# A change to a kernel

A Trainium2 kernel in raw Bass. Each change is traced through the code before it is run; then its result is given, and at the end why.

## The inputs

From the reference program:

~~~python
kernel_name = 'mk_adj_seq_d1_adj_r2_39fcec'
_drawn_inputs = setup_inputs
def setup_inputs(seed: int=0):
    np.random.seed(seed)
    _w = jnp.asarray
    def _rec_inputs():
        import jax
        import jax.numpy as jnp
        _gk = jax.random.key(seed)
        x = 0.0003765 + 1 * jax.random.normal(jax.random.fold_in(_gk, 1), (64, 128, 256), jnp.float32)
        _w = (1.0 + jnp.arange(128, dtype=jnp.float32)) ** (-0.5)
        _w = _w / _w.mean()
        _pij = jnp.clip(0.0625 * _w[:, None] * _w[None, :], 0.0, 1.0)
        _a = jax.random.uniform(jax.random.fold_in(_gk, 2), (64, 128, 128)) < _pij
        adj = _a.astype(jnp.int32)
        return (x, adj)
    x, adj = _rec_inputs()
    def _L0_gnn_setup():
        import jax, jax.numpy as jnp
        import numpy as np
        B, N, H, D = (8, 512, 256, 4)
        EPS = 1e-08
        LN_EPS = 1e-05
        def _linear(x, W, b):
            return x @ W.T + b
        key = jax.random.key(seed)
        ks = jax.random.split(key, 20)
        inp = {'adj': jax.random.randint(ks[0], (B, N, N), 0, D + 1, dtype=jnp.int32), 'relative_pos': jax.random.randint(ks[1], (B, N, N), 0, 16, dtype=jnp.int32), 'hid': jax.random.normal(ks[2], (B, N, H), dtype=jnp.float32), 'Wd': jax.random.normal(ks[3], (H, D * H), dtype=jnp.float32) * (1.0 / np.sqrt(D * H)), 'bd': jnp.zeros((H,), jnp.float32)}
        s = 1.0 / np.sqrt(H)
        for i, nm in enumerate(['ri', 'rh', 'zi', 'zh', 'ni', 'nh']):
            inp['W' + nm] = jax.random.normal(ks[4 + i], (H, H), dtype=jnp.float32) * s
            inp['b' + nm] = jnp.zeros((H,), jnp.float32)
        inp['gamma'] = jnp.ones((H,), jnp.float32)
        inp['beta'] = jnp.zeros((H,), jnp.float32)
        return inp
    _L0_gnn_all = _L0_gnn_setup()
    _L0_gnn_in = {k: v for k, v in _L0_gnn_all.items() if k in ('Wd', 'bd', 'Wri', 'bri', 'Wrh', 'brh', 'Wzi', 'bzi', 'Wzh', 'bzh', 'Wni', 'bni', 'Wnh', 'bnh', 'gamma', 'beta')}
    del _L0_gnn_all
    return {'x': x, 'adj': adj, 'L0_gnn_Wd': _L0_gnn_in['Wd'], 'L0_gnn_bd': _L0_gnn_in['bd'], 'L0_gnn_Wri': _L0_gnn_in['Wri'], 'L0_gnn_bri': _L0_gnn_in['bri'], 'L0_gnn_Wrh': _L0_gnn_in['Wrh'], 'L0_gnn_brh': _L0_gnn_in['brh'], 'L0_gnn_Wzi': _L0_gnn_in['Wzi'], 'L0_gnn_bzi': _L0_gnn_in['bzi'], 'L0_gnn_Wzh': _L0_gnn_in['Wzh'], 'L0_gnn_bzh': _L0_gnn_in['bzh'], 'L0_gnn_Wni': _L0_gnn_in['Wni'], 'L0_gnn_bni': _L0_gnn_in['bni'], 'L0_gnn_Wnh': _L0_gnn_in['Wnh'], 'L0_gnn_bnh': _L0_gnn_in['bnh'], 'L0_gnn_gamma': _L0_gnn_in['gamma'], 'L0_gnn_beta': _L0_gnn_in['beta']}
def setup_inputs(seed=0):
    import zlib
    import numpy as np
    out = dict(_drawn_inputs(seed))
    spreads = {'L0_gnn_bd': (0.0, 0.1),
     'L0_gnn_bri': (0.0, 0.66),
     'L0_gnn_brh': (0.0, 0.615),
     'L0_gnn_bzi': (0.0, 0.1),
     'L0_gnn_bzh': (0.0, 0.1),
     'L0_gnn_bni': (0.0, 0.1),
     'L0_gnn_bnh': (0.0, 0.1),
     'L0_gnn_gamma': (1.0, 0.2),
     'L0_gnn_beta': (0.0, 0.1)}
    factors = {'L0_gnn_Wri': 2.797}
    for name, (base, spread) in spreads.items():
        noise = np.random.default_rng([zlib.crc32(name.encode()), seed]).standard_normal(out[name].shape)
        drawn = base * np.exp(spread * noise) if base else spread * noise
        out[name] = jnp.asarray(drawn.astype(out[name].dtype))
    for name, factor in factors.items():
        out[name] = (out[name] * factor).astype(out[name].dtype)
    return out
~~~

## The kernel

This version passes the check below. Parts that the changes do not touch are left out, as marked.

~~~python
import concourse.bass as bass
from concourse import mybir
from contextlib import ExitStack
GRAPHS, N, H, D = 64, 128, 256, 4
EPS, LN_EPS = 1e-8, 1e-5
HC = H // 128
PAIRS = GRAPHS // 2
LAG_GATES = 2
LAG_MIX = LAG_GATES + 1
LAG_NORM = LAG_MIX + 1
STEPS = PAIRS + LAG_NORM
XRING = 4
BODY = XRING
HEAD = 2
# ... lines 15 to 17 left out
ODD, EVEN = 1, 0
GATE = 3 * 128
A21, A22, A11, A12, S1, S3, S2, S4 = range(8)
B11, B21, B22, T1, T2, T3, T4, B12 = range(8)
# ... lines 22 to 26 left out
def gnn_kernel(nc, x, xT, adjT, wdT, wgT, bd, vectors, out):
# ... lines 28 to 30 left out
    with ctx:
# ... lines 32 to 35 left out
        def sem(name):
            return ctx.enter_context(nc.semaphore(name))
# ... lines 38 to 47 left out
        vec_rows = sb("vec_rows", [128, 4 * H])
        gamma_rows, beta_rows = slice(2 * H, 3 * H), slice(3 * H, 4 * H)
# ... lines 50 to 79 left out
        c_sb = later(1024, 4).rearrange("p (g j f) -> p g j f", g=2, j=2)
        rz_sb = later(3072, 2).rearrange("p (g j f) -> p g j f", g=2, j=2)
# ... lines 82 to 90 left out
        end_out = sides(scratch[:, 1536:2048])
# ... lines 92 to 96 left out
        end_rstd = sb("end_rstd", [128, 2])
        half_bias = sb("half_bias", [128, 512])
        more_vec = x_rows[:, 0, :, :].rearrange("p g f -> p (g f)")
        y_bank = [bank("y_bank0"), bank("y_bank1")]
# ... lines 101 to 105 left out
        mix = bank("mix")
# ... lines 107 to 109 left out
        end_n, end_d, end_mix = sides(alpha[:, :]), sides(gamma[:, :]), (y_bank[0][:, 0:H], t_bank[:, 0:H])
# ... lines 111 to 125 left out
        wx_sum = sem("wx_sum")
# ... lines 127 to 139 left out
        xsum_ready = sem("xsum_ready")
        xshi1_ready = sem("xshi1_ready")
        xslo1_ready = sem("xslo1_ready")
        masks_ready = sem("masks_ready")
# ... lines 144 to 149 left out
        ylo_ready = [sem("ylo0_ready"), sem("ylo1_ready")]
        p_first = sem("p_first")
        p_scaled = sem("p_scaled")
        p_done = sem("p_done")
# ... lines 154 to 174 left out
        c11_ready = sem("c11_ready")
        c12_ready = sem("c12_ready")
        c21_ready = sem("c21_ready")
        c22_ready = sem("c22_ready")
        rz_ready = sem("rz_ready")
        rn_ready = sem("rn_ready")
        pre_ready = sem("pre_ready")
        tanh_ready = sem("tanh_ready")
        from_ready = sem("from_ready")
        zpart_ready = sem("zpart_ready")
        mix_ready = sem("mix_ready")
# ... lines 186 to 189 left out
        scaled_ready = sem("scaled_ready")
# ... lines 191 to 201 left out
        end_mix_ready = sem("end_mix_ready")
        end_stats_ready = sem("end_stats_ready")
        end_mv_ready = sem("end_mv_ready")
# ... lines 205 to 212 stand in the diff
        def run_steps(eng, step):
            for i in range(HEAD, FIRST):
# ... lines 215 to 220 left out
        def has_pair(k):
            return 0 <= k < PAIRS
# ... lines 223 to 230 left out
        def load_wd(eng, b, c):
            eng.dma_start(wd_f[:, c, half(b)], wdT[:, c, half(b)]).then_inc(wd_loaded[b * HC + c], 16)
        @block.sync
        def _(sp):
            def load_x(k, index):
                sp.dma_start(x_f[:, k % 2, 0:4, :], xT[index].rearrange("p (b n) -> p b n", b=4))\
                    .then_inc(x_loaded[k % 2], 16)
            def load_adj(k, index):
                sp.dma_start(adj_in[:, k % 2, :], adjT[index]).then_inc(adj_loaded[k % 2], 16)
# ... lines 240 to 247 stand in the diff
                sp.dma_start(dst[:, 0:PLAIN, :], src[:, 0:PLAIN, :]).then_inc(signal, 16)
                sp.dma_start(dst[:, B12, :], src[:, PLAIN, :]).then_inc(signal, 16)
            load_gates(0, wx_f, wx_loaded)
            load_adj(1, 1)
            sp.wait_ge(xlo0_ready, 1)
            load_x(2, 2)
            sp.dma_start(bd_rows[:, :], bd.partition_broadcast(128)).then_inc(bd_loaded, 16)
            load_gates(1, wo_f, wo_loaded)
            sp.dma_start(vec_rows[:, :], vectors[0:4 * H].partition_broadcast(128)).then_inc(vec_loaded, 16)
            sp.dma_start(half_bias[:, :], vectors[4 * H:6 * H].partition_broadcast(128)).then_inc(vec_loaded, 16)
# ... lines 258 to 268 stand in the diff
                    load_x(i, up(i + 2))
                    sp.wait_ge(masks_ready, up(D * (i + 1), D))
                    load_adj(i, up(i + 2))
                k = i - LAG_GATES
                if has_pair(k):
                    if k == 0:
                        sp.wait_ge(half_bias_ready, 1)
                    if k >= 2:
                        sp.wait_ge(from_ready, up(k - 1))
                    sp.dma_start(x_rows[:, k % 2, :, :], x[up(k)].rearrange("p (g f) -> p g f", g=2))\
                        .then_inc(rows_loaded[k % 2], 16)
                j = i - LAG_NORM
                if has_pair(j):
                    sp.wait_ge(result_ready, up(2 * j + 2, 2))
                    sp.dma_start(out[up(j)].rearrange("p (g f) -> p g f", g=2), normed[:, j % 2, :, :])\
                        .then_inc(stored[j % 2], 16)
            def rows(k):
                sp.wait_ge(from_ready, k - 1)
                sp.dma_start(x_rows[:, k % 2, :, :], x[k].rearrange("p (g f) -> p g f", g=2))\
                    .then_inc(rows_loaded[k % 2], 16)
            def store(j):
                sp.dma_start(out[j].rearrange("p (g f) -> p g f", g=2), normed[:, j % 2, :, :]).then_inc(stored[j % 2], 16)
            def tail():
                rows(PAIRS - 2)
                sp.wait_ge(result_ready, 2 * (PAIRS - 3))
# ... lines 294 to 307 left out
        def _(pe):
# ... lines 309 to 522 left out
            def tail():
# ... lines 524 to 541 left out
                product(gamma, S1, T1).then_inc(p5_done, 1)
                pe.wait_ge(beta_seeded, PAIRS - 1)
                product(alpha, S2, T2).then_inc(p6_done, 1)
                pe.wait_ge(out_ready, 2 * PAIRS)
                transposes()
                product(beta, A12, B21).then_inc(p2_done, 1)
                pe.wait_ge(u2_ready, PAIRS - 2)
                product(alpha, S3, T3).then_inc(p7_done, 1)
                pe.wait_ge(wx_ready, WBLOCKS)
                pe.wait_ge(wo_ready, WBLOCKS)
                from_x((ODD, 0))
                pe.wait_ge(u3_ready, PAIRS - 2)
                product(alpha, A22, T4).then_inc(p4_done, 1)
                pe.wait_ge(c22_ready, PAIRS - 1)
                product(gamma, S4, B22).then_inc(p3_done, 1)
                pe.wait_ge(olo_ready, PAIRS)
                from_o((ODD, 0))
                from_x((ODD, 1))
                from_o((ODD, 1))
# ... lines 561 to 564 left out
                from_o((EVEN, 1))
            head()
            run_steps(pe, step)
# ... lines 568 to 573 stand in the diff
            nc.scalar.activation(x_hi[:, 0, 0:4, :], x_f[:, 0, 0:4, :], ACT.Copy).then_inc(xhi0_ready, 1)
            for b in range(2):
                for c in range(HC):
                    act.wait_ge(wd_loaded[b * HC + c], 16)
                    nc.scalar.activation(wd_hi[:, c, half(b)], wd_f[:, c, half(b)], ACT.Copy)\
                        .then_inc(wd_hi_ready, 1)
            def weights_x(w):
                if w in PLAIN_BLOCKS:
                    act.wait_ge(wx_loaded, 32)
                else:
                    act.wait_ge(wx_sum, 4)
                nc.scalar.activation(wx_hi[:, w, :], wx_f[:, w, :], ACT.Copy).then_inc(wx_hi_ready, 1)
            def weights_o(w):
                if w in PLAIN_BLOCKS:
                    act.wait_ge(wo_loaded, 32)
                else:
                    act.wait_ge(wo_sum, 4)
                nc.scalar.activation(wo_hi[:, w, :], wo_f[:, w, :], ACT.Copy).then_inc(wo_hi_ready, 1)
            def head():
                def y_high(k, g, b):
                    act.wait_ge(y_done[b], 2 * k + g + 1)
                    nc.scalar.activation(y_hi[:, g, half(b)], y_bank[b][:, :], ACT.Copy).then_inc(yhi_ready[b], 1)
                def scale(k, g):
                    act.wait_ge(p_first, 2 * k + g + 1)
                    act.wait_ge(ratio_ready, k + 1)
                    for b in range(2):
                        nc.scalar.activation(p_bank[:, b * H:(b + 1) * H], p_bank[:, b * H:(b + 1) * H], ACT.Copy,
                                             scale=ratio[:, k % 2, g, b:b + 1]).then_inc(p_scaled, 1)
                y_high(0, 0, 0)
                act.wait_ge(x_loaded[1], 16)
                nc.scalar.activation(x_hi[:, 1, 0:4, :], x_f[:, 1, 0:4, :], ACT.Copy).then_inc(xhi0_ready, 1)
                y_high(0, 0, 1)
                weights_x(B11)
                y_high(0, 1, 0)
# ... lines 608 to 636 stand in the diff
                q, m = i - LAG_GATES, i - LAG_MIX
                def y_high(g, b):
                    if has_pair(i):
                        act.wait_ge(y_done[b], up(2 * i + g + 1, 2))
                        nc.scalar.activation(y_hi[:, g, half(b)], y_bank[b][:, :], ACT.Copy)\
                            .then_inc(yhi_ready[b], 1)
                def scale(k, g):
                    act.wait_ge(p_first, up(2 * k + g + 1, 2))
                    act.wait_ge(ratio_ready, up(k + 1))
                    for b in range(2):
                        nc.scalar.activation(p_bank[:, b * H:(b + 1) * H], p_bank[:, b * H:(b + 1) * H], ACT.Copy,
                                             scale=ratio[:, k % 2, g, b:b + 1]).then_inc(p_scaled, 1)
                if i == HEAD:
# ... lines 650 to 656 stand in the diff
                    if q == 1:
                        act.wait_ge(bias_ready, 1)
                    nc.scalar.activation(gamma[:, :], bias_step[:, :], ACT.Copy).then_inc(gamma_loaded, 1)
                    y_high(0, 0)
                if q >= 1:
                    act.wait_ge(p1_done, up(q + 1))
                    act.wait_ge(c11_ready, up(q))
                    nc.scalar.activation(beta[:, :], alpha[:, :], ACT.Copy).then_inc(beta_seeded, 1)
                if has_pair(m):
                    act.wait_ge(c11_ready, up(m + 1))
                    act.wait_ge(c21_ready, up(m + 1))
                    act.wait_ge(c22_ready, up(m + 1))
                    act.wait_ge(c12_ready, up(m + 1))
                    if m >= 1:
                        act.wait_ge(zpart_ready, up(m))
                        act.wait_ge(rn_ready, up(m))
                    else:
                        act.wait_ge(wx_ready, WBLOCKS)
                    nc.scalar.activation(rz_sb[:, :, :, :], c_sb[:, :, :, 128:GATE], ACT.Sigmoid).then_inc(rz_ready, 1)
                if has_pair(i + 1):
                    k = i + 1
                    act.wait_ge(xsum_ready, up(3 * k, 3))
                    if k >= XRING:
                        act.wait_ge(p3_done, up(i - 2))
                    nc.scalar.activation(x_hi[:, k % XRING, :, :], x_f[:, k % 2, :, :], ACT.Copy).then_inc(xhi_ready, 1)
# ... lines 682 to 749 left out
            def tail():
# ... lines 751 to 753 left out
                def sigmoid(k):
                    for ready in (c11_ready, c21_ready, c22_ready, c12_ready):
                        act.wait_ge(ready, k + 1)
                    act.wait_ge(zpart_ready, k)
                    act.wait_ge(rn_ready, k)
                    nc.scalar.activation(rz_sb[:, :, :, :], c_sb[:, :, :, 128:GATE], ACT.Sigmoid).then_inc(rz_ready, 1)
# ... lines 760 to 768 left out
                def scale_norm(k):
# ... lines 770 to 772 left out
                    for g in range(2):
                        nc.scalar.activation(normed[:, k % 2, g, :], mix[:, g * H:(g + 1) * H], ACT.Copy,
                                             scale=rstd[:, g:g + 1]).then_inc(late_scaled, 1)
# ... lines 776 to 784 left out
                for b in range(2):
                    nc.scalar.activation(p_bank[:, b * H:(b + 1) * H], p_bank[:, b * H:(b + 1) * H], ACT.Copy,
                                         scale=ratio[:, last % 2, 1, b:b + 1]).then_inc(p_scaled, 1)
                act.wait_ge(c12_ready, last - 1)
                nc.scalar.activation(gamma[:, :], bias_step[:, :], ACT.Copy).then_inc(gamma_loaded, 1)
                act.wait_ge(p1_done, last)
                act.wait_ge(c11_ready, last - 1)
                nc.scalar.activation(beta[:, :], alpha[:, :], ACT.Copy).then_inc(beta_seeded, 1)
                sigmoid(last - 2)
                act.wait_ge(ylo_ready[0], 2 * PAIRS)
                seed((ODD, 0), vec_rows[:, 0:512])
                act.wait_ge(p6_done, last)
                act.wait_ge(c12_ready, last - 1)
                nc.scalar.activation(u2_sb[:, :], alpha[:, :], ACT.Copy).then_inc(u2_ready, 1)
# ... lines 799 to 806 left out
                act.wait_ge(p7_done, last)
                act.wait_ge(c22_ready, last - 1)
# ... lines 809 to 822 stand in the diff
                tanh(last - 1)
                act.wait_ge(c21_ready, last)
                end_tanh(ODD, 2)
                act.wait_ge(x_gates_done, 1)
                nc.scalar.activation(end_nh, beta[:, 0:128], ACT.Copy).then_inc(end_nh_ready, 1)
                scale_norm(last - 2)
                end_gate((EVEN, 0), end_r_ready)
# ... lines 830 to 838 stand in the diff
        @block.vector
        def _(dve):
            def make_masks(k, place):
                dve.wait_ge(adj_loaded[k % 2], place)
                for d in range(D):
                    nc.vector.tensor_scalar(*label_masks(k, d)).then_inc(masks_ready, 1)
            def weights_sums():
                dve.wait_ge(wx_loaded, 32)
                nc.vector.tensor_tensor(wx_f[:, T1, :], wx_f[:, B12, :], wx_f[:, B11, :], ALU.subtract).then_inc(wx_sum, 1)
                nc.vector.tensor_tensor(wx_f[:, T3, :], wx_f[:, B12, :], wx_f[:, B22, :], ALU.subtract).then_inc(wx_sum, 1)
                dve.wait_ge(wx_sum, 2)
                nc.vector.tensor_tensor(wx_f[:, T2, :], wx_f[:, B22, :], wx_f[:, T1, :], ALU.subtract).then_inc(wx_sum, 1)
                dve.wait_ge(wx_sum, 3)
                nc.vector.tensor_tensor(wx_f[:, T4, :], wx_f[:, B21, :], wx_f[:, T2, :], ALU.subtract).then_inc(wx_sum, 1)
            def weights_x(w):
                dve.wait_ge(wx_hi_ready, ASKED.index(w) + 1)
                nc.vector.tensor_tensor(*split_lo(wx_lo[:, w, :], wx_f[:, w, :], wx_hi[:, w, :])).then_inc(wx_ready, 1)
            def head():
                def y_low(k, g, b):
                    dve.wait_ge(yhi_ready[b], 2 * k + g + 1)
                    nc.vector.tensor_tensor(*split_lo(y_lo[:, g, half(b)], y_bank[b][:, :], y_hi[:, g, half(b)]))\
                        .then_inc(ylo_ready[b], 1)
# ... lines 861 to 865 left out
                def invert(k):
                    dve.wait_ge(count_done, k + 1)
                    nc.vector.tensor_scalar(counts[:, k, :, :], t_bank[:, 0:2 * D].rearrange("p (g d) -> p g d", g=2),
                                            EPS, None, ALU.add).then_inc(counts_ready, 1)
                    dve.wait_ge(counts_ready, k + 1)
                    nc.vector.reciprocal(rcount[:, k, :, :], counts[:, k, :, :]).then_inc(rcount_ready, 1)
                    dve.wait_ge(rcount_ready, k + 1)
                    nc.vector.tensor_tensor(ratio[:, k, :, :], rcount[:, k, :, 0:4:2], counts[:, k, :, 1:4:2], ALU.mult)\
                        .then_inc(ratio_ready, 1)
                def sum_labels(k, g):
                    dve.wait_ge(p_done, 2 * k + g + 1)
                    if k >= 1:
                        dve.wait_ge(t_done, k)
                    nc.vector.scalar_tensor_tensor(out_rows[:, g, :], p_bank[:, 0:H], rcount[:, k, g, 1:2],
                                                   bd_rows[:, :], ALU.mult, ALU.add).then_inc(half_ready, 1)
                    dve.wait_ge(half_ready, 2 * k + g + 1)
                    nc.vector.scalar_tensor_tensor(out_rows[:, g, :], p_bank[:, H:2 * H], rcount[:, k, g, 3:4],
                                                   out_rows[:, g, :], ALU.mult, ALU.add).then_inc(out_ready, 1)
# ... lines 884 to 887 left out
                make_masks(0, 16)
                weights_d(1)
                weights_d(2)
                weights_d(3)
# ... lines 892 to 911 stand in the diff
                    .then_inc(half_bias_ready, 1)
                blocks = t_bank[:, :].rearrange("p (b n) -> p b n", b=4)
# ... lines 914 to 916 left out
                    .then_inc(osum_ready, 4)
                nc.vector.tensor_tensor(*split_lo(o_lo[:, 0, 3, :], blocks[:, 0, :], o_hi[:, 0, 3, :])).then_inc(olo_ready, 1)
# ... lines 919 to 926 stand in the diff
                    if has_pair(i):
                        dve.wait_ge(yhi_ready[b], up(2 * i + g + 1, 2))
                        nc.vector.tensor_tensor(*split_lo(y_lo[:, g, half(b)], y_bank[b][:, :], y_hi[:, g, half(b)]))\
                            .then_inc(ylo_ready[b], 1)
                def sum_labels(k, g):
                    dve.wait_ge(p_done, up(2 * k + g + 1, 2))
                    if k >= 1:
                        dve.wait_ge(t_done, up(k))
                    nc.vector.scalar_tensor_tensor(out_rows[:, g, :], p_bank[:, 0:H], rcount[:, k % 2, g, 1:2],
                                                   bd_rows[:, :], ALU.mult, ALU.add).then_inc(half_ready, 1)
                    dve.wait_ge(half_ready, up(2 * k + g + 1, 2))
                    nc.vector.scalar_tensor_tensor(out_rows[:, g, :], p_bank[:, H:2 * H], rcount[:, k % 2, g, 3:4],
                                                   out_rows[:, g, :], ALU.mult, ALU.add).then_inc(out_ready, 1)
                def count_add(k):
# ... lines 941 to 943 left out
                    nc.vector.tensor_scalar(counts[:, k % 2, :, :], t_bank[:, 0:2 * D].rearrange("p (g d) -> p g d", g=2),
                                            EPS, None, ALU.add).then_inc(counts_ready, 1)
# ... lines 946 to 963 left out
                def next_masks():
                    dve.wait_ge(p_done, up(2 * i, 2))
                    make_masks(i + 1, up(16 * ((i + 1) // 2 + 1), 8))
# ... lines 967 to 971 left out
                if i > HEAD:
                    count_add(i)
                if has_pair(j):
                    norm_centre(0)
                if i > HEAD:
                    count_invert(i)
                if has_pair(j):
                    norm_centre(1)
                if i > HEAD:
                    count_ratio(i)
                if has_pair(j):
# ... lines 983 to 985 left out
                    for g in range(2):
                        dve.wait_ge(scaled_ready, up(2 * j + g + 1, 2))
                        nc.vector.scalar_tensor_tensor(normed[:, j % 2, g, :], mix[:, g * H:(g + 1) * H],
# ... lines 989 to 995 stand in the diff
                    count_add(i)
                    count_invert(i)
                    count_ratio(i)
                sum_labels(i - 1, 1)
# ... lines 1000 to 1006 stand in the diff
                        dve.wait_ge(pre_ready, up(m))
                        dve.wait_ge(result_ready, up(2 * m, 2))
                    nc.vector.tensor_tensor(mix[:, :].rearrange("p (g j f) -> p g j f", g=2, j=2),
                                            c_sb[:, :, :, 0:128],
                                            rz_sb[:, :, 0, :].rearrange("p g (j f) -> p g j f", j=2), ALU.mult)\
                        .then_inc(rn_ready, 1)
                    dve.wait_ge(rn_ready, up(m + 1))
                    if m >= 1:
                        dve.wait_ge(tanh_ready, up(m))
                    nc.vector.tensor_tensor(pre_n[:, :].rearrange("p (g j f) -> p g j f", g=2, j=2),
                                            mix[:, :].rearrange("p (g j f) -> p g j f", g=2, j=2),
                                            c_sb[:, :, :, GATE:512], ALU.add).then_inc(pre_ready, 1)
                y_low(0, 1)
                if has_pair(i - 1):
# ... lines 1021 to 1024 left out
                    nc.vector.tensor_tensor(o_sums[:, S1 - 3, :], o_sums[:, A21, :], blocks[:, A22, :], ALU.add)\
# ... lines 1026 to 1036 left out
                                            ALU.subtract).then_inc(osum_ready, 1)
                if has_pair(m):
                    dve.wait_ge(zpart_ready, up(m + 1))
# ... lines 1040 to 1048 stand in the diff
                    if q >= 1:
                        dve.wait_ge(pre_ready, up(q))
                        dve.wait_ge(rz_ready, up(q))
                    nc.vector.tensor_tensor(c_sb[:, 0, 1, :], gamma[:, :], u3_sb[:, :], ALU.add).then_inc(c22_ready, 1)
                if has_pair(i):
                    sum_labels(i, 0)
                if has_pair(m):
                    norm_stats(0)
                y_low(1, 1)
                if has_pair(m):
                    norm_stats(1)
# ... lines 1060 to 1067 stand in the diff
                    if q >= 1:
                        dve.wait_ge(pre_ready, up(q))
                        dve.wait_ge(rz_ready, up(q))
                    nc.vector.tensor_tensor(c_sb[:, 1, 1, :], gamma[:, :], u2_sb[:, :], ALU.add).then_inc(c12_ready, 1)
            def tail():
                last = PAIRS - 1
                def centre(k, g):
                    dve.wait_ge(mv_ready, 2 * k + 2)
                    nc.vector.scalar_tensor_tensor(mix[:, g * H:(g + 1) * H], mix[:, g * H:(g + 1) * H],
                                                   mean_var[:, g, 0:1], vec_rows[:, gamma_rows],
                                                   ALU.subtract, ALU.mult).then_inc(scaled_ready, 1)
                def normal(k):
                    dve.wait_ge(rstd_ready, k + 1)
                    dve.wait_ge(stored[k % 2], 16 * (k // 2))
                    for g in range(2):
                        dve.wait_ge(scaled_ready, 2 * k + g + 1)
                        nc.vector.scalar_tensor_tensor(normed[:, k % 2, g, :], mix[:, g * H:(g + 1) * H],
# ... lines 1085 to 1091 stand in the diff
                                            rz_sb[:, :, 0, :].rearrange("p g (j f) -> p g j f", j=2), ALU.mult)\
                        .then_inc(rn_ready, 1)
                    dve.wait_ge(rn_ready, k + 1)
                    dve.wait_ge(tanh_ready, k)
                    nc.vector.tensor_tensor(four(pre_n[:, :]), four(place[:, :]), c_sb[:, :, :, GATE:512], ALU.add)\
                        .then_inc(pre_ready, 1)
                def mixed(k):
                    dve.wait_ge(zpart_ready, k + 1)
                    dve.wait_ge(pre_ready, k + 1)
                    nc.vector.tensor_tensor(mix[:, :], z_part[:, :], n_sb[:, :], ALU.add).then_inc(mix_ready, 1)
                def moments(k):
                    dve.wait_ge(mix_ready, k + 1)
                    dve.wait_ge(mv_ready, 2 * k)
                    for g in range(2):
                        nc.vector.bn_stats(stats[:, g, :], mix[:, g * H:(g + 1) * H]).then_inc(stats_ready[g], 1)
# ... lines 1107 to 1113 left out
                def end_sum(g, j, n):
                    dve.wait_ge(gates_done[g, j], 1)
                    dve.wait_ge(end_rn_ready, n)
                    nc.vector.tensor_tensor(end_pre[:, g, j * 128:(j + 1) * 128], gate_bank[g, j][:, GATE:512],
                                            end_rn[:, g, j * 128:(j + 1) * 128], ALU.add).then_inc(end_pre_ready, 1)
                def end_mixed(g, n):
# ... lines 1120 to 1128 left out
                    nc.vector.tensor_tensor(end_mix[g], end_part[:, g, :], end_n[:, g, :], ALU.add)\
                        .then_inc(end_mix_ready, 1)
                def end_stats_of(g, n):
                    dve.wait_ge(end_mix_ready, n)
                    nc.vector.bn_stats(end_stats[:, g, :], end_mix[g]).then_inc(end_stats_ready, 1)
# ... lines 1134 to 1136 left out
                def end_centre(g, n):
                    dve.wait_ge(end_mv_ready, n)
                    nc.vector.scalar_tensor_tensor(end_mix[g], end_mix[g], end_mv[:, g, 0:1],
                                                   vec_rows[:, gamma_rows], ALU.subtract, ALU.mult).then_inc(end_centred, 1)
                def end_normal(g, n):
                    dve.wait_ge(end_centred, n)
                    dve.wait_ge(end_rstd_ready, n)
                    nc.vector.scalar_tensor_tensor(end_out[:, g, :], end_mix[g], end_rstd[:, g:g + 1],
# ... lines 1145 to 1151 stand in the diff
                                               bd_rows[:, :], ALU.mult, ALU.add).then_inc(half_ready, 1)
# ... lines 1153 to 1160 stand in the diff
                nc.vector.tensor_tensor(*split_lo(o_lo[:, last % 2, 0:3, :], blocks[:, 1:4, :], o_hi[:, last % 2, 0:3, :]))
                nc.vector.tensor_tensor(*split_lo(o_lo[:, last % 2, 3, :], blocks[:, 0, :], o_hi[:, last % 2, 3, :]))\
                    .then_inc(olo_ready, 1)
                dve.wait_ge(p5_done, last)
# ... lines 1165 to 1170 stand in the diff
                nc.vector.tensor_tensor(c_sb[:, ODD, 1, :], gamma[:, :], u2_sb[:, :], ALU.add).then_inc(c12_ready, 1)
                moments(last - 2)
                dve.wait_ge(c12_ready, last)
                hidden(last - 1, gamma)
                dve.wait_ge(t_done, PAIRS)
                end_hidden(ODD, 0, 1, y_bank[0][:, 0:128])
                end_sum(ODD, 0, 1)
                dve.wait_ge(end_z_ready, 1)
                end_hidden(ODD, 1, 1, y_bank[1][:, 0:128])
                end_sum(ODD, 1, 2)
# ... lines 1181 to 1184 left out
                end_mixed(ODD, 1)
                dve.wait_ge(late_scaled, 2)
                mixed(last - 1)
                end_stats_of(ODD, 1)
# ... lines 1189 to 1193 left out
                end_mean(ODD, 1)
                end_centre(ODD, 1)
                centre(last - 1, 0)
                centre(last - 1, 1)
                end_mixed(EVEN, 2)
# ... lines 1199 to 1204 stand in the diff
            tail()
        @block.gpsimd
        def _(pool):
# ... lines 1208 to 1210 left out
            load_wd(pool, 0, 1)
            nc.gpsimd.memset(ones_bf[:, :], 1.0)
            nc.gpsimd.memset(ln_eps[:, :], LN_EPS)
# ... lines 1214 to 1220 stand in the diff
                    pool.wait_ge(xslo1_ready, 1)
# ... lines 1222 to 1232 stand in the diff
                nc.gpsimd.tensor_tensor(*split_lo(wo_lo[:, w, :], wo_f[:, w, :], wo_hi[:, w, :])).then_inc(wo_ready, 1)
            def head():
                same = lambda n, k=1: n
# ... lines 1236 to 1255 stand in the diff
                        .then_inc(wo_sum, 1)
                    pool.wait_ge(wo_sum, 2)
                    nc.gpsimd.tensor_tensor(wo_f[:, T2, :], wo_f[:, B22, :], wo_f[:, T1, :], ALU.subtract)\
                        .then_inc(wo_sum, 1)
                    pool.wait_ge(wo_sum, 3)
                    nc.gpsimd.tensor_tensor(wo_f[:, T4, :], wo_f[:, B21, :], wo_f[:, T2, :], ALU.subtract)\
                        .then_inc(wo_sum, 1)
                if has_pair(i + 1):
                    k = i + 1
                    sum_blocks(k, up, up(16 * (k // 2 + 1), 8))
# ... lines 1266 to 1268 left out
                if has_pair(m):
                    pool.wait_ge(tanh_ready, up(m + 1))
                    pool.wait_ge(rows_loaded[m % 2], up(16 * (m // 2 + 1), 8))
                    if m >= 1:
                        pool.wait_ge(zpart_ready, up(m))
# ... lines 1274 to 1276 left out
                    if m >= 1:
                        pool.wait_ge(mix_ready, up(m))
                    nc.gpsimd.tensor_tensor(z_part[:, :].rearrange("p (g f) -> p g f", g=2), rz_sb[:, :, 1, :],
                                            from_n[:, :].rearrange("p (g f) -> p g f", g=2), ALU.mult)\
                        .then_inc(zpart_ready, 1)
# ... lines 1282 to 1301 left out
            def tail():
                last = PAIRS - 1
                def mixing(m):
                    pool.wait_ge(tanh_ready, m + 1)
                    pool.wait_ge(rows_loaded[m % 2], 16 * (m // 2 + 1))
                    pool.wait_ge(zpart_ready, m)
# ... lines 1308 to 1310 left out
                    pool.wait_ge(mix_ready, m)
                    nc.gpsimd.tensor_tensor(z_part[:, :].rearrange("p (g f) -> p g f", g=2), rz_sb[:, :, 1, :],
                                            from_n[:, :].rearrange("p (g f) -> p g f", g=2), ALU.mult)\
                        .then_inc(zpart_ready, 1)
                def root(m):
                    pool.wait_ge(mv_ready, 2 * m + 2)
                    nc.gpsimd.tensor_tensor(var_eps[:, :], mean_var[:, :, 1], ln_eps[:, :], ALU.add).then_inc(ve_ready, 1)
                    pool.wait_ge(ve_ready, m + 1)
                    nc.gpsimd.tensor_tensor(rstd[:, :], var_eps[:, :], power[:, :], ALU.pow).then_inc(rstd_ready, 1)
                def end_root(g, n):
                    pool.wait_ge(end_mv_ready, n)
                    nc.gpsimd.tensor_tensor(end_ve[:, g:g + 1], end_mv[:, g, 1:2], ln_eps[:, 0:1], ALU.add)                        .then_inc(end_ve_ready, 1)
                    pool.wait_ge(end_ve_ready, n)
                    nc.gpsimd.tensor_tensor(end_rstd[:, g:g + 1], end_ve[:, g:g + 1], power[:, 0:1], ALU.pow)                        .then_inc(end_rstd_ready, 1)
                def add_beta(m, n):
                    pool.wait_ge(late_scaled, 2 * n)
                    nc.gpsimd.tensor_tensor(normed[:, m % 2, :, :], normed[:, m % 2, :, :],
                                            vec_rows[:, beta_rows].unsqueeze(1).broadcast_to([128, 2, H]), ALU.add)\
                        .then_inc(late_ready, 1)
                mixing(last - 2)
# ... lines 1331 to 1343 stand in the diff
def kernel(x, adj, L0_gnn_Wd, L0_gnn_bd, L0_gnn_Wri, L0_gnn_bri, L0_gnn_Wrh, L0_gnn_brh, L0_gnn_Wzi, L0_gnn_bzi,
           L0_gnn_Wzh, L0_gnn_bzh, L0_gnn_Wni, L0_gnn_bni, L0_gnn_Wnh, L0_gnn_bnh, L0_gnn_gamma, L0_gnn_beta):
# ... lines 1346 to 1359 left out
    wd = np.asarray(L0_gnn_Wd).reshape(H, D, H).transpose(1, 0, 2).reshape(D * H, H)
# ... lines 1361 to 1379 left out
~~~

## The check

Each version is built for the chip and then run in the instruction-level simulator with its race detector on. The run must end, and the outputs must be finite and agree with the reference within bounds. A version can fail by a data race, a semaphore race, a deadlock, NaN or inf, wrong values, a read of memory that it has not written, or a refusal by the build. The simulator fills memory that was never written with NaN and refuses most reads of bytes that still belong to an earlier tile. The race detector takes semaphore waits and drains, with what follows from them, as order. Queue order serves between TensorE's matmuls and transposes, except in the row-tile case below; on another engine it does not order a compute instruction's write after an earlier compute instruction's read, whatever the distance. It also counts as data races, when nothing orders them, two engines on one PSUM bank and 32-partition quadrant, reads included; two matmuls from different row tiles of one tiling mode into one bank and quadrant; and two Pool instructions in which different Q7 cores both read or both write the same 16 partitions, the cores being counted from each operand's start partition. A wait on an engine's compute instruction covers its earlier compute instructions. Most reads of SBUF or PSUM bytes last written under another tensor's name are refused, padding included.

## Change 1, to the kernel above

~~~diff
--- before.py
+++ after.py
@@ -205,8 +205,8 @@
         end_ve_ready = sem("end_ve_ready")
         end_rstd_ready = sem("end_rstd_ready")
         end_centred = sem("end_centred")
-        end_scaled = sem("end_scaled")
         end_ready = [sem("end_ready0"), sem("end_ready1")]
+        late_r_ready = sem("late_r_ready")
         late_scaled = sem("late_scaled")
         late_ready = sem("late_ready")
         result_ready = sem("result_ready")
@@ -240,8 +240,6 @@
             load_x(0, 0)
             load_wd(sp, 0, 0)
             sp.dma_start(adj_in[:, 0, :], adjT[0]).then_inc(adj_loaded[0], 16)
-            load_wd(sp, 1, 0)
-            load_wd(sp, 1, 1)
             load_x(1, 1)
             def load_gates(part, dst, signal):
                 src = wgT[part].rearrange("p (b f) -> p b f", b=4)
@@ -258,11 +256,11 @@
             sp.dma_start(more_vec[:, :], vectors[6 * H:8 * H].partition_broadcast(128)).then_inc(vec_loaded, 16)
             sp.wait_ge(masks_ready, D)
             load_adj(2, 2)
+            sp.wait_ge(masks_ready, 2 * D)
+            load_adj(3, 3)
             sp.wait_ge(xlo0_ready, 2)
             sp.wait_ge(xslo1_ready, 1)
             load_x(3, 3)
-            sp.wait_ge(masks_ready, 2 * D)
-            load_adj(3, 3)
             def step(i, up):
                 if has_pair(i + 2):
                     sp.wait_ge(xlo_ready, up(i - 1))
@@ -568,6 +566,8 @@
             tail()
         @block.scalar
         def _(act):
+            load_wd(act, 1, 0)
+            load_wd(act, 1, 1)
             act.wait_ge(ident_zero, 1)
             nc.scalar.activation(warm[:, :], power[:, 0:1], ACT.Sigmoid)
             act.wait_ge(x_loaded[0], 16)
@@ -608,29 +608,31 @@
                 scale(0, 0)
                 weights_x(B21)
                 y_high(0, 1, 1)
-                act.wait_ge(xsum_ready, 6)
+                act.wait_ge(xsum_ready, 3)
                 nc.scalar.activation(x_hi[:, 2, :, :], x_f[:, 0, :, :], ACT.Copy).then_inc(xhi_ready, 1)
                 y_high(1, 0, 0)
                 scale(0, 1)
                 weights_o(B11)
                 weights_o(B21)
                 y_high(1, 0, 1)
+                act.wait_ge(xsum_ready, 6)
                 nc.scalar.activation(x_hi[:, 1, 4:8, :], x_f[:, 1, 4:8, :], ACT.Copy).then_inc(xshi1_ready, 1)
                 weights_x(B12)
+                weights_o(B12)
                 y_high(1, 1, 0)
-                scale(1, 0)
                 act.wait_ge(t_done, 1)
                 nc.scalar.activation(o_hi[:, 0, 0:3, :], t_bank[:, N:4 * N].rearrange("p (b n) -> p b n", b=3), ACT.Relu)\
                     .then_inc(oshi_ready, 1)
                 nc.scalar.activation(o_hi[:, 0, 3, :], t_bank[:, 0:N], ACT.Relu).then_inc(ohi_ready, 1)
+                scale(1, 0)
                 act.wait_ge(ohi_ready, 1)
                 nc.scalar.activation(t_bank[:, :], t_bank[:, :], ACT.Relu).then_inc(relu_ready, 2)
+                y_high(1, 1, 1)
                 act.wait_ge(bias0_ready, 1)
                 act.wait_ge(banks_marked, 1)
                 nc.scalar.activation(alpha[:, :], vec_rows[:, 0:512], ACT.Copy).then_inc(alpha_loaded, 1)
-                y_high(1, 1, 1)
                 weights_x(B22)
-                weights_o(B12)
+                weights_o(B22)
                 act.wait_ge(half_bias_ready, 1)
                 nc.scalar.activation(gamma[:, :], half_bias[:, :], ACT.Copy).then_inc(gamma_loaded, 1)
             def step(i, up):
@@ -650,7 +652,6 @@
                     y_high(0, 0)
                     scale(1, 1)
                     nc.scalar.activation(beta[:, :], vec_rows[:, 0:512], ACT.Copy).then_inc(beta_seeded, 1)
-                    weights_o(B22)
                 else:
                     scale(i - 1, 1)
                     act.wait_ge(c12_ready, up(q))
@@ -809,14 +810,19 @@
                 nc.scalar.activation(u3_sb[:, :], alpha[:, :], ACT.Copy).then_inc(u3_ready, 1)
                 evict(ODD, beta, p2_done, c11_ready)
                 act.wait_ge(half_bias_ready, 1)
-                act.wait_ge(ylo_ready[1], 2 * PAIRS)
+                act.wait_ge(pre_ready, last - 1)
                 seed((ODD, 1), half_bias[:, :])
                 act.wait_ge(out_ready, 2 * PAIRS)
                 seed((EVEN, 0), vec_rows[:, 0:512])
                 act.wait_ge(c11_ready, last)
                 seed((EVEN, 1), half_bias[:, :])
                 evict(EVEN, alpha, p4_done, c21_ready)
-                sigmoid(last - 1)
+                for ready in (c11_ready, c21_ready, c22_ready, c12_ready):
+                    act.wait_ge(ready, last)
+                act.wait_ge(zpart_ready, last - 1)
+                act.wait_ge(rn_ready, last - 1)
+                nc.scalar.activation(rz_sb[:, :, 0, :], c_sb[:, :, 0, 128:GATE], ACT.Sigmoid).then_inc(late_r_ready, 1)
+                nc.scalar.activation(rz_sb[:, :, 1, :], c_sb[:, :, 1, 128:GATE], ACT.Sigmoid).then_inc(rz_ready, 1)
                 act.wait_ge(xlo_ready, last - 1)
                 end_gate((ODD, 0), end_r_ready)
                 end_gate((ODD, 1), end_z_ready)
@@ -830,9 +836,6 @@
                 end_tanh(EVEN, 4)
                 end_gate((EVEN, 1), end_z_ready)
                 scale_norm(last - 1)
-                act.wait_ge(end_centred, 1)
-                act.wait_ge(end_rstd_ready, 1)
-                nc.scalar.activation(end_out[:, ODD, :], end_mix[ODD], ACT.Copy, scale=end_rstd[:, ODD:ODD + 1])                    .then_inc(end_scaled, 1)
             head()
             run_steps(act, step)
             tail()
@@ -892,20 +895,21 @@
                 y_low(0, 0, 0)
                 invert(0)
                 y_low(0, 0, 1)
+                make_masks(1, 16)
+                y_low(0, 1, 0)
                 weights_x(B11)
-                y_low(0, 1, 0)
-                weights_x(B21)
                 dve.wait_ge(bd_loaded, 16)
                 sum_labels(0, 0)
                 y_low(0, 1, 1)
                 y_low(1, 0, 0)
-                make_masks(1, 16)
+                weights_x(B21)
                 sum_labels(0, 1)
+                y_low(1, 0, 1)
+                invert(1)
+                make_masks(2, 32)
                 dve.wait_ge(vec_loaded, 48)
                 nc.vector.tensor_tensor(vec_rows[:, 128:GATE], vec_rows[:, 128:GATE], more_vec[:, 0:H], ALU.add)\
                     .then_inc(bias0_ready, 1)
-                y_low(1, 0, 1)
-                invert(1)
                 y_low(1, 1, 0)
                 weights_x(B12)
                 nc.vector.tensor_tensor(half_bias[:, 128:GATE], half_bias[:, 128:GATE], more_vec[:, H:2 * H], ALU.add)\
@@ -919,8 +923,6 @@
                 sum_labels(1, 0)
                 y_low(1, 1, 1)
                 weights_x(B22)
-                dve.wait_ge(p_done, 2)
-                make_masks(2, 32)
             def step(i, up):
                 q, m, j = i - LAG_GATES, i - LAG_MIX, i - LAG_NORM
                 def y_low(g, b):
@@ -989,7 +991,7 @@
                                                        rstd[:, g:g + 1], vec_rows[:, beta_rows],
                                                        ALU.mult, ALU.add).then_inc(result_ready, 1)
                 y_low(0, 0)
-                if has_pair(i + 1) and i > HEAD:
+                if has_pair(i + 1):
                     next_masks()
                 if i == HEAD:
                     weights_sums()
@@ -1000,7 +1002,9 @@
                 if i == HEAD:
                     nc.vector.tensor_tensor(bias_step[:, :], half_bias[:, :], vec_rows[:, 0:512], ALU.subtract)\
                         .then_inc(bias_ready, 1)
-                    next_masks()
+                if i == HEAD + 1:
+                    weights_x(T3)
+                    weights_x(T4)
                 if has_pair(m):
                     dve.wait_ge(rz_ready, up(m + 1))
                     if m >= 1:
@@ -1040,9 +1044,6 @@
                     dve.wait_ge(pre_ready, up(m + 1))
                     nc.vector.tensor_tensor(mix[:, :], z_part[:, :], n_sb[:, :], ALU.add).then_inc(mix_ready, 1)
                 y_low(1, 0)
-                if i == HEAD:
-                    weights_x(T1)
-                    weights_x(T2)
                 if q >= 1:
                     dve.wait_ge(p5_done, up(q + 1))
                     dve.wait_ge(u3_ready, up(q))
@@ -1060,8 +1061,8 @@
                     norm_sums(0)
                     norm_sums(1)
                 if i == HEAD:
-                    weights_x(T3)
-                    weights_x(T4)
+                    weights_x(T1)
+                    weights_x(T2)
                 if q >= 1:
                     dve.wait_ge(p3_done, up(q + 1))
                     dve.wait_ge(u2_ready, up(q))
@@ -1085,7 +1086,10 @@
                                                        rstd[:, g:g + 1], vec_rows[:, beta_rows],
                                                        ALU.mult, ALU.add).then_inc(result_ready, 1)
                 def hidden(k, place):
-                    dve.wait_ge(rz_ready, k + 1)
+                    if k == last - 1:
+                        dve.wait_ge(late_r_ready, 1)
+                    else:
+                        dve.wait_ge(rz_ready, k + 1)
                     dve.wait_ge(pre_ready, k)
                     four = lambda t: t.rearrange("p (g j f) -> p g j f", g=2, j=2)
                     nc.vector.tensor_tensor(four(place[:, :]), c_sb[:, :, :, 0:128],
@@ -1145,7 +1149,6 @@
                                                    vec_rows[:, beta_rows], ALU.mult, ALU.add).then_inc(end_ready[g], 1)
                 centre(last - 3, 0)
                 centre(last - 3, 1)
-                normal(last - 3)
                 dve.wait_ge(p_done, 2 * PAIRS)
                 dve.wait_ge(t_done, last)
                 nc.vector.scalar_tensor_tensor(out_rows[:, 1, :], p_bank[:, 0:H], rcount[:, last % 2, 1, 1:2],
@@ -1153,8 +1156,9 @@
                 dve.wait_ge(half_ready, 2 * PAIRS)
                 nc.vector.scalar_tensor_tensor(out_rows[:, 1, :], p_bank[:, H:2 * H], rcount[:, last % 2, 1, 3:4],
                                                out_rows[:, 1, :], ALU.mult, ALU.add).then_inc(out_ready, 1)
-                dve.wait_ge(result_ready, 2 * (last - 2))
-                hidden(last - 2, mix)
+                dve.wait_ge(ylo_ready[1], 2 * PAIRS)
+                hidden(last - 2, y_bank[1])
+                normal(last - 3)
                 blocks = t_bank[:, :].rearrange("p (b n) -> p b n", b=4)
                 dve.wait_ge(relu_ready, 2 * last + 1)
                 dve.wait_ge(ohi_ready, PAIRS)
@@ -1165,6 +1169,7 @@
                 dve.wait_ge(u3_ready, last - 1)
                 dve.wait_ge(rz_ready, last - 1)
                 nc.vector.tensor_tensor(c_sb[:, EVEN, 1, :], gamma[:, :], u3_sb[:, :], ALU.add).then_inc(c22_ready, 1)
+                dve.wait_ge(result_ready, 2 * (last - 2))
                 mixed(last - 2)
                 dve.wait_ge(p3_done, last)
                 dve.wait_ge(u2_ready, last - 1)
@@ -1199,6 +1204,7 @@
                 end_stats_of(EVEN, 2)
                 end_mean(EVEN, 2)
                 end_centre(EVEN, 2)
+                end_normal(ODD, 1)
                 end_normal(EVEN, 2)
             head()
             run_steps(dve, step)
@@ -1214,7 +1220,8 @@
             pool.wait_ge(ident_zero, 2)
             nc.gpsimd.affine_select(out=ident[:, :], in_=ident[:, :], compare_op=ALU.not_equal, fill=1.0,
                                     base=0, pattern=[[-1, 128]], channel_multiplier=1).then_inc(const_ready, 1)
-            def sum_blocks(k, up, loaded):
+            def sum_blocks(k, up, loaded, place=None):
+                place = k if place is None else place
                 a = x_f[:, k % 2, :, :]
                 pool.wait_ge(x_loaded[k % 2], loaded)
                 if k == 3:
@@ -1222,11 +1229,11 @@
                 elif k >= 4:
                     pool.wait_ge(xlo_ready, up(k - 3))
                 nc.gpsimd.tensor_tensor(a[:, S1, :], a[:, A21, :], a[:, A22, :], ALU.add).then_inc(xsum_ready, 1)
-                pool.wait_ge(xsum_ready, up(3 * k - 2, 3))
+                pool.wait_ge(xsum_ready, up(3 * place - 2, 3))
                 nc.gpsimd.tensor_tensor(a[:, S3:S2 + 1, :], a[:, A21:S1 + 1:4, :],
                                         a[:, A11, :].unsqueeze(1).broadcast_to([128, 2, N]), ALU.subtract)\
                     .then_inc(xsum_ready, 1)
-                pool.wait_ge(xsum_ready, up(3 * k - 1, 3))
+                pool.wait_ge(xsum_ready, up(3 * place - 1, 3))
                 nc.gpsimd.tensor_tensor(a[:, S4, :], a[:, A12, :], a[:, S2, :], ALU.subtract).then_inc(xsum_ready, 1)
             def weights_o(w):
                 pool.wait_ge(wo_hi_ready, ASKED.index(w) + 1)
@@ -1236,20 +1243,24 @@
                 pool.wait_ge(xhi0_ready, 2)
                 nc.gpsimd.tensor_tensor(*split_lo(x_lo[:, 1, 0:4, :], x_f[:, 1, 0:4, :], x_hi[:, 1, 0:4, :]))\
                     .then_inc(xlo0_ready, 1)
-                sum_blocks(1, same, 16)
-                sum_blocks(2, same, 32)
+                pool.wait_ge(masks_ready, 2 * D)
+                sum_blocks(2, same, 32, 1)
+                sum_blocks(1, same, 16, 2)
                 pool.wait_ge(xhi_ready, 1)
                 nc.gpsimd.tensor_tensor(*split_lo(x_lo[:, 2, :, :], x_f[:, 0, :, :], x_hi[:, 2, :, :])).then_inc(xlo_ready, 1)
                 weights_o(B11)
+                pool.wait_ge(masks_ready, 3 * D)
                 weights_o(B21)
                 pool.wait_ge(xshi1_ready, 1)
                 nc.gpsimd.tensor_tensor(*split_lo(x_lo[:, 1, 4:8, :], x_f[:, 1, 4:8, :], x_hi[:, 1, 4:8, :]))\
                     .then_inc(xslo1_ready, 1)
                 weights_o(B12)
+                weights_o(B22)
             def step(i, up):
                 q, m = i - LAG_GATES, i - LAG_MIX
                 if i == HEAD:
-                    weights_o(B22)
+                    pool.wait_ge(masks_ready, 4 * D)
+                    pool.wait_ge(wx_sum, 4)
                     nc.gpsimd.tensor_tensor(wo_f[:, T1, :], wo_f[:, B12, :], wo_f[:, B11, :], ALU.subtract)\
                         .then_inc(wo_sum, 1)
                     nc.gpsimd.tensor_tensor(wo_f[:, T3, :], wo_f[:, B12, :], wo_f[:, B22, :], ALU.subtract)\
@@ -1331,13 +1342,12 @@
                 pool.wait_ge(result_ready, 2 * (last - 2))
                 root(last - 2)
                 mixing(last - 1)
+                pool.wait_ge(mix_ready, last)
                 add_beta(last - 2, 1)
                 root(last - 1)
                 end_root(ODD, 1)
                 add_beta(last - 1, 2)
                 end_root(EVEN, 2)
-                pool.wait_ge(end_scaled, 1)
-                nc.gpsimd.tensor_tensor(end_out[:, ODD, :], end_out[:, ODD, :], vec_rows[:, beta_rows], ALU.add)                    .then_inc(end_ready[ODD], 1)
             head()
             run_steps(pool, step)
             tail()
~~~

### Trace

1. The hunks in order.
- Semaphores: `end_scaled` goes and `late_r_ready` comes.
- SP: two `load_wd` calls move to the ACT queue, and `load_adj(3, 3)` moves ahead of `load_x(3, 3)`.
- ACT head: `xsum_ready` waits of 3 and 6, `scale(1, 0)` after `o_hi`, `y_high(1, 1, 1)` before the alpha seed, and earlier `weights_o` calls.
- ACT tail: `seed((ODD, 1))` waits on `pre_ready`, `sigmoid(last - 1)` is split in two, and the ODD scale is removed.
- DVE: masks, `invert(1)` and weight splits move; `hidden(last - 2)` goes to `y_bank[1]`; `normal(last - 3)` comes later; `end_normal(ODD, 1)` is added.
- Pool: `sum_blocks` gains `place`, order 2 then 1; waits on `masks_ready`, `wx_sum` and `mix_ready` are added; the ODD beta add is removed.

2. ACT-issued `load_wd(act, 1, 0/1)`. The Trainium skill's DMA page allows plain DMAs from ACT. Each transfer keeps its own `wd_loaded[b * HC + c]`, and the reader waits for 16 on that semaphore, so which queue issues it does not matter.

3. Does `place` keep `xsum_ready` consistent? `sum_blocks(2, same, 32, 1)` goes 0→1, waits 1, →2, waits 2, →3. `sum_blocks(1, same, 16, 2)` goes to 4, waits 4, 5, waits 5, 6. ACT's wait for 3 now guards `x_hi[:, 2]` from `x_f[:, 0]`, which is pair 2, and its wait for 6 guards `x_hi[:, 1, 4:8]`. Pair 3 has `place = k`, waits 7 and 8 and ends at 9, as `3 * k` asks. Pool is the only incrementer.

4. Could the early Pool waits close a cycle? `masks_ready` at 8 needs `make_masks(1, 16)`, which follows `y_low(0, 0, 1)` on DVE. Its inputs are `y_high(0, 0, 1)`, `wd`, the first x splits and `adj_loaded[1]` at 16, which SP issues before any wait. At 12, `make_masks(2, 32)` needs `load_adj(2, 2)` (after `masks_ready` 4), `sum_labels(0, 1)` and `invert(1)`. The printed lines give these no need of `wo` B21 or `xslo1`.

5. Old masks overwritten too soon? The removed `p_done` wait of 2 is replaced by `sum_labels(0, 1)`, which waits `p_done` at 2*0+1+1 = 2 and comes before `make_masks(2, 32)`. `invert(0)` has taken `count_done` 1. At HEAD, `next_masks` waits `p_done` 4, after `invert(1)`; `adj_loaded[1]` reaches 32 through `load_adj(3, 3)`, which needs only `masks_ready` 8.

6. At HEAD, DVE reaches `p_done` 4 before `weights_sums` and the pair-2 count. ACT emits `scale(1, 1)` straight after `y_high(0, 0)`, and its waits are `p_first` 4 and `ratio_ready` 2, the latter met by `invert(1)`. Pool's waits for `masks_ready` 16 and `wx_sum` 4 follow from DVE work that waits on no `wo_sum`. PE's own step is left out.

7. T blocks. T1 and T2 now come after `sum_labels(2, 0)` and `y_low(1, 1)`; T3 and T4 follow `sum_labels(2, 1)` in the next step. Is the first T product asked sooner? `c22` uses `u3_ready` at `up(q)` beside `p5_done` at `up(q + 1)`, so the T3 result is first counted for pair 1, not pair 0. Pair 1 is q=1, in step 3. In the printed PE tail, T3 follows the `out_ready` wait and the transposes, so a matching step has T3 behind `sum_labels(2, 1)`. The step itself is unseen. The `wx_ready` increments stay in the order T1, T2, T3, T4.

8. ACT head order. `scale(1, 0)` now stands behind `t_done` 1, and `y_high(1, 1, 1)` before alpha. If PE needed `p_scaled` for pair 1 before the pair-0 transposes, that would hang; PE head is left out. DVE's `sum_labels(1, 0)` already waits `t_done` 1, since it overwrites `out_rows`, and the transposes need `out_ready` 2. No printed line closes a cycle. For alpha, `bias0_ready` follows `y_low(1, 0, 1)` and `make_masks(2, 32)`, whose ACT inputs were issued earlier.

9. `weights_o(B22)` in the Pool head needs four `wo_hi_ready`. ACT now issues B11, B21, B12, B22 in its head, all gated by `wo_loaded` 32, so the counts agree.

10. Tail: `hidden(last - 2, y_bank[1])`. The product goes to PSUM as fp32, and the following add has one PSUM input and one SBUF input, which is legal. The last readers of the bank are `y_high` and then `y_low`, closed by `ylo_ready[1]` 64. The next writer shown, `seed((ODD, 1), ...)`, exchanged that wait for `pre_ready` 30, and `hidden(29)` raises it from 29 to 30 after reading the bank. Cycle? `hidden(29)` needs `rz_ready` 30, from `sigmoid(last - 2)`, earlier on ACT than the seed, and `tanh_ready` 29.

11. `normal(last - 3)` now runs after `hidden`, so `mix` must still hold pair 28. It does, since `y_bank[1]` takes the scratch role. The next write of `mix`, `mixed(last - 2)`, has the moved wait `result_ready` 58 = 2*29, which `normal(28)` completes. Nothing printed that `hidden` waits for depends on 58.

12. Split sigmoid. Its four c waits of 31, `zpart_ready` 30 and `rn_ready` 30 are kept, so old r and z are consumed. Slot 0 of `rz_sb` is r, read by `hidden(last - 1)` after `late_r_ready`; slot 1 is z, read by Pool `mixing(last - 1)` after `tanh_ready` 31. That tanh is a later ACT instruction, and a wait on it covers the z half. `rz_ready` still rises once.

13. `end_normal(ODD, 1)` waits `end_centred` 1 and `end_rstd_ready` 1, both ODD first, and increments `end_ready[ODD]` once, replacing the Pool increment. No printed use of `end_scaled` remains. `end_mix[ODD]` is in `t_bank`, and the removed ACT read leaves DVE alone there.

14. Pool's `mix_ready` 31 before `add_beta(last - 2, 1)`: `mixed(last - 1)` needs `zpart_ready` 31, issued just before by `mixing(last - 1)`, and `late_scaled` 2 from ACT. Whether SP loads the last rows before it waits on `late_ready` is in left-out lines; no printed need runs back.

15. No race, count error or illegal operand appears. The riskiest new access is the `y_bank[1]` scratch, closed by `ylo_ready[1]` 64 before it and `act.wait_ge(pre_ready, last - 1)` after it. What remains is a hang through the unseen PE order in steps 6 to 8. The forecast is a pass.

Verdict before the run: it passes the check (chance of passing: 77 in 100).

### Result

The version passed the check. It also gave the right result on a Trainium2 chip.

## Why change 1 passed

A near version failed with a data race:

~~~text
RaceCondition: Single-core race (core 0)
WRITE(mix) without proper synchronization with prior op READ(mix) which is DVE instruction #1030, but this WRITE is only synchronized with DVE instructions through #1029.
[cut]
~~~

From that version to this one:

~~~diff
--- before.py
+++ after.py
@@ -1170,4 +1170,5 @@
                 dve.wait_ge(rz_ready, last - 1)
                 nc.vector.tensor_tensor(c_sb[:, EVEN, 1, :], gamma[:, :], u3_sb[:, :], ALU.add).then_inc(c22_ready, 1)
+                dve.wait_ge(result_ready, 2 * (last - 2))
                 mixed(last - 2)
                 dve.wait_ge(p3_done, last)
~~~

The weakest place is the reuse of `mix` in the DVE tail. Previously `dve.wait_ge(result_ready, 2 * (last - 2))` stood before `hidden(last - 2, mix)`, itself a writer of `mix`. Now `hidden` writes `y_bank[1]`, and `normal(last - 3)`, which reads `mix`, runs after it. The next write of `mix` is `mixed(last - 2)`.

With `last` = 31, the moved wait asks for 2 * 29 = 58. `normal(28)` raises `result_ready` to 57 and 58, so both reads have ended.

The near version lacks just that line. `mixed` then waits on `zpart_ready` 30 and `pre_ready` 30. The latter comes from the add in `hidden(29)`, issued before `normal(28)`, so it covers no read of `normal`. The message, "WRITE(mix) without proper synchronization", fits: #1030 is likely a `normal` read and #1029 likely that add; the message names neither.

The deciding rule is the checker's, as stated: queue order on DVE does not order a write after an earlier read. The Trainium skill says only that the DVE's DRAIN does not make a read-after-write safe. What the near version would do on a chip is not shown.

The trace in hindsight. The forecast was right. Step 11 decided it: it names `mixed(last - 2)` as the next write of `mix` and closes it with the moved wait at 58, the line whose absence fails the near version. 

Step 15 ranks `y_bank[1]` as riskiest, while the near run shows `mix` failing once its wait goes. Step 10 rests on a guess: `gate_bank` is left out, so that `seed((ODD, 1), ...)` writes `y_bank[1]` is inferred from the exchanged wait. Steps 6, 7 and 8 leave the PE order open, and step 14 the SP tail; the pass settles these doubts about hangs for the simulator, and the right result on the chip agrees.

To carry over. When a scratch operand moves to another buffer and a reader of the old buffer is moved later on DVE, find the old buffer's next writer and check that semaphore waits or drains, with what follows from them, order it after that reader, for example a wait on a count which that reader itself or a later DVE compute instruction raises; a count raised before that reader does not cover it.
